# A change to a kernel

A Trainium2 kernel in raw Bass. Each change is traced through the code before it is run; then its result is given, and at the end why.

## The inputs

From the reference program:

~~~python
kernel_name = 'mk_audio_tower_d1_tok_audfeat1024_r4_69e794'
~~~

The reference program's inputs, by name, type and shape:

~~~text
x: float32 [32, 750, 256]
L0_tok_h0: float32 [8]
L0_attn_Wk: float32 [256, 256]
L0_attn_Wr: float32 [256, 256]
L0_attn_Wo: float32 [256, 256]
L0_attn_time_decay: float32 [256]
L0_attn_time_first: float32 [256]
L0_ffn_router_w: float32 [256, 8]
L0_ffn_router_b: float32 [8]
L0_ffn_W1: float32 [8, 256, 1024]
L0_ffn_b1: float32 [8, 1024]
L0_ffn_W2: float32 [8, 1024, 256]
L0_ffn_b2: float32 [8, 256]
~~~

## The kernel

This version passes the check below. Parts that the changes do not touch are left out, as marked.

~~~python
from contextlib import ExitStack
import concourse.bass as bass
from concourse import mybir
ALU = mybir.AluOpType
ACT = mybir.ActivationFunctionType
F32 = mybir.dt.float32
F32R = mybir.dt.float32r
BF16 = mybir.dt.bfloat16
I32 = mybir.dt.int32
U32 = mybir.dt.uint32
AX = mybir.AxisListType
P = 128
B, T_IN, C = 32, 750, 256
# ... lines 14 to 17 left out
NTOK = B * T
PAIRS = B // 2
HC = C // P
SEQ = 2 * HC
TP = T + 1
REST = T - P
# ... lines 24 to 32 left out
PAIR_TOK = 2 * T
E, FF = 8, 1024
FC = FF // P
TS, TH, TQ = 512, 256, 128
R, RH, RQ = TS // P, TH // P, TQ // P
NB, NH, NQ = 20, 8, 7
SMALL = [RH, RH] + [RQ, RH] * (NQ - 1) + [RQ]
SIZES = [R] * (NB - len(SMALL)) + [r for s in SMALL for r in (R, s)]
MAXT = NTOK // TS
REG = NTOK + TS
NT = NB + NH + NQ
# ... lines 44 to 46 left out
ROW = C + 3
# ... lines 48 to 70 left out
    def at(self, per_pair, more=0):
        return self.q * per_pair + more
    def slot_at(self, per_use, more=0):
# ... lines 74 to 77 left out
KNOWN, AHEAD, DEEP = 7, 3, 4
assert KNOWN * PAIR_TOK * 2 > (AHEAD - 1) * TS + E * (TS - 1) and DEEP >= AHEAD
class Tables:
    def __init__(self, nc, ctx):
# ... lines 82 to 98 left out
        assert B1AT + 2 * HC * TS == 4 * NKI * C and B1AT <= SETUP
# ... lines 100 to 114 left out
        self.w_in, self.tid_in, self.x_in = ([sem(f"{n}{s}") for s in range(2)] for n in ("w_in", "tid_in", "x_in"))
class Fetch:
    def __init__(self, pool, tables, ew, rows, lists):
        self.pool, self.tables, self.ew, self.rows_of, self.lists = pool, tables, ew, rows, lists
        self.groups = {n: lists.rearrange("(g r) a -> g (r a)", r=n) for n in (R, RH, RQ)}
# ... lines 120 to 125 left out
    def weights(self, j):
        t = self.tables
        self.pool.indirect_dma_start(t.raw[:, j.s, :], None, self.ew, bass.IndirectOffsetOnAxis(t.idx[:, j.i, 0:1], 0)).then_inc(t.w_in[j.s], 16)
    def tokens(self, j):
        t = self.tables
        self.pool.indirect_dma_start(t.tid[:, j.s, 0:j.r, :].rearrange("p r a -> p (r a)"), None, self.groups[j.r],
                                     bass.IndirectOffsetOnAxis(t.idx[:, j.i, 1:2], 0)).then_inc(t.tid_in[j.s], 16)
    def rows(self, j, blocks, upto=NTOK + 1):
        t = self.tables
        for r in blocks:
            self.pool.indirect_dma_start(t.xg[:, j.s, r, :], None, self.rows_of[0:upto, :],
                                         bass.IndirectOffsetOnAxis(t.tid[:, j.s, r, 0:1], 0)).then_inc(t.x_in[j.s], 16)
def indices(dve, tables, j):
    dve.tensor_copy(tables.idx[:, j.i, :].unsqueeze(1), tables.table[:, bass.ds(j.col, 1), :]).then_inc(tables.idx_ready, 1)
# ... lines 140 to 146 left out
def tokens_to_experts(nc, x, taps, taps_down, wkT, wrT, woT, decay, first, rw, rb, ew, out, rows, lists, tables):
# ... lines 148 to 154 left out
    with ctx:
        wk, wr, wo = sb("wk", [P, HC, C]), sb("wr", [P, HC, C]), sb("wo", [P, HC, C])
# ... lines 157 to 162 left out
        for n in (BAND1, BAND2, K_FIRST * P, K_REST * REST, R * C, LIST // P // FILL * LW, 3 * C):
# ... lines 164 to 166 left out
        nobody, xn = nobody.bitcast(U32), xn.rearrange("p (t c) -> p t c", c=C)
        ident = tables.ident
        before, ones = sb("before", [P, P], BF16), sb("ones", [P, P], BF16)
# ... lines 170 to 194 left out
        h1 = sb("h1", [P, 2, 3, C])
# ... lines 196 to 202 left out
        reach_i, nth_i = sb("reach_i", [P, E, DEEP], I32), sb("nth_i", [P, AHEAD], I32)
        whole, behind = sb("whole", [P, E, DEEP]), sb("behind", [P, AHEAD, E, DEEP])
        at, group = sb("at", [P, AHEAD]), sb("group", [P, AHEAD])
# ... lines 206 to 234 left out
        xt = [conv_ps[:, 512 * k:512 * k + TS] for k in range(HC)]
# ... lines 236 to 240 left out
        def _(sp):
# ... lines 242 to 260 left out
            sp.dma_start(rows[NTOK:NTOK + 1, :], zrow[0:1, 0:ROW]).then_inc(zeroed, 16)
            sp.dma_start(out[NTOK:NTOK + TS, :].rearrange("(p r) c -> p (r c)", p=P),
                         zrow[:, :]).then_inc(zeroed, 16)
            def put(q, dst, src, done):
                sp.dma_start(dst[q.at(PAIR_TOK):q.at(PAIR_TOK, PAIR_TOK), :].rearrange("(t p) c -> p t c", p=P), src).then_inc(done, 16)
# ... lines 266 to 268 left out
            def put_rows(q):
                sp.wait_ge(choice, q.at(N_CHOICE, 11))
                sp.wait_ge(placing, q.at(N_PLACE, 7))
                put(q, rows, xs[:, q.q % XS], rows_stored[q.q % XS])
# ... lines 273 to 289 left out
        def _(pool):
# ... lines 291 to 294 left out
            pool.iota(tables.jcol_i[:, 0:NB], [[1, NB]], base=-AHEAD, channel_multiplier=0).then_inc(iotas, 1)
            pool.iota(tables.jcol_i[:, NB:NB + NH], [[1, NH]], base=0, channel_multiplier=0).then_inc(iotas, 1)
            pool.iota(tables.jcol_i[:, NB + NH:NC], [[1, NQ]], base=0, channel_multiplier=0).then_inc(iotas, 1)
            pool.iota(tables.lim_i[:, :], [[TS, MAXT]], base=TS - TQ + 1, channel_multiplier=0).then_inc(iotas, 1)
            pool.iota(tables.part_i[:, 0:R], [[1, R]], base=0, channel_multiplier=R).then_inc(iotas, 1)
            pool.iota(tables.part_i[:, R:R + 1], [[0, 1]], base=0, channel_multiplier=1).then_inc(iotas, 1)
            pool.iota(reach_i[:, :, :], [[REG, E], [TS, DEEP]], base=TS, channel_multiplier=0).then_inc(iotas, 1)
            pool.iota(nth_i[:, :], [[1, AHEAD]], base=0, channel_multiplier=0).then_inc(iotas, 1)
# ... lines 303 to 315 left out
            fetch, t1 = Fetch(pool, tables, ew, rows, lists), t0.nxt()
            def h_read(words):
                pool.wait_ge(ln2, Pair((words - 1) // (3 * C)).at(N_LN2, 1))
            def first_lists():
                pool.wait_ge(tables.idx_ready, AHEAD)
# ... lines 321 to 324 left out
                h_read(2 * R * ROW + WROW)
                fetch.weights(t0)
            def first_rows(j, blocks):
                for s in range(XS):
                    pool.wait_ge(rows_stored[s], 16 * len(range(s, KNOWN, XS)))
                pool.wait_ge(tables.tid_in[j.s], 16)
                h_read(2 * R * ROW)
                fetch.rows(j, blocks, KNOWN * PAIR_TOK)
            def second_weights():
                h_read(2 * (R * ROW + WROW))
                fetch.weights(t1)
            def body(p0, p1, p2, p3, p4):
# ... lines 337 to 342 left out
                if p4 and p4.q == KNOWN + 2:
                    first_rows(t0, range(3, R))
                    first_rows(t1, range(0, 2))
                if p4 and p4.q == KNOWN + 3:
                    first_rows(t1, range(2, R))
# ... lines 348 to 359 left out
        def _(act):
# ... lines 361 to 364 left out
            def hidden_in(q):
                act.wait_ge(conv_done, q.at(1, 1))
                act.activation(h[:, q.at(3):q.at(3, 3), :], conv_ps[:, 0:3 * C].rearrange("p (t c) -> p t c", c=C),
# ... lines 368 to 373 left out
            def root(q, stats, n, at, var, lv, rs, done):
                act.wait_ge(stats, q.at(n, at))
                act.activation(lv[:, :], var, ACT.Ln, bias=c_eps[:, 0:1]).then_inc(done, 1)
                act.wait_ge(done, q.at(2, 1))
                act.activation(rs[:, :], lv[:, :], ACT.Exp, scale=-0.5).then_inc(done, 1)
# ... lines 379 to 382 left out
            def norm_1(q):
                act.wait_ge(ln1, q.at(N_LN1, N_LN1))
                act.wait_ge(t1_done, q.at(HC))
                for t in range(3):
                    act.activation(xn[:, t, :], tile_of_h(q, t), ACT.Identity,
                                   bias=nb1[:, t:t + 1], scale=rs1[:, t:t + 1]).then_inc(xn_ready, 1)
            def norm_2(q):
                act.wait_ge(ln2, q.at(N_LN2, N_LN2))
                act.wait_ge(rows_stored[q.q % XS], q.q // XS * 16)
                for t in range(3):
                    act.activation(xs[:, q.q % XS, t, 0:C], h1[:, q.s, t, :], ACT.Identity,
                                   bias=nb2[:, t:t + 1], scale=rs2[:, t:t + 1]).then_inc(xn2_ready, 1)
# ... lines 395 to 412 left out
            def decays(q):
                act.wait_ge(diffs, q.at(N_DIFF, 2))
                for n, (sign, bias) in enumerate(((1.0, nw), (-1.0, w))):
                    for k in range(HC):
                        a = slice(2 * k, 2 * k + 2)
                        act.activation(dist[:, n, a, :], dl[:, a, :], ACT.Relu, bias=bias[:, k:k + 1], scale=sign).then_inc(clamped, 1)
# ... lines 419 to 421 left out
            def now(q):
                for k in range(HC):
                    a = slice(2 * k, 2 * k + 2)
                    act.activation(ey[:, a, :], dl[:, a, :], ACT.Exp, bias=u[:, k:k + 1]).then_inc(exps, 1)
# ... lines 426 to 435 left out
            def first_weights(pieces):
                act.wait_ge(tables.w_in[0], 16)
# ... lines 438 to 473 left out
            def drain(p1, p2, p3, p4):
# ... lines 475 to 495 left out
                if p2 and not p1:
                    first_weights(range(3, FC))
# ... lines 498 to 502 left out
        def _(pe):
# ... lines 504 to 513 left out
            for i, (dst, lhs, rhs, s) in enumerate(mats):
                last = pe.matmul(dst, lhs, rhs, start=i == 0 or mats[i - 1][3] != s, stop=i == len(mats) - 1 or mats[i + 1][3] != s)
            last.then_inc(filt_done, 1)
            pe.wait_ge(ready, 2)
            pe.wait_ge(consts, 4)
            def transposes(src, dst, done, k):
                for t in range(3):
                    last = pe.transpose(dst[:, t * P:(t + 1) * P], src[:, t, k * P:(k + 1) * P], ident[:, :])
                last.then_inc(done, 1)
# ... lines 523 to 525 left out
            def conv(q):
# ... lines 527 to 529 left out
                for t in range(3):
                    for n in range(HALF_N):
                        for half, (b, part) in enumerate(thirds[2 * t:2 * t + 2]):
                            if n < len(part):
                                weights, block = part[n]
                                last = pe.matmul(conv_ps[half * REST:(half + 1) * REST, t * C:(t + 1) * C], weights, xin[:, q.s, b, block, :],
                                                 start=n == 0, stop=n == len(part) - 1)
                last.then_inc(conv_done, 1)
            def project(q):
# ... lines 539 to 541 left out
                for t in range(3):
                    for k in range(HC):
                        last = pe.matmul(wo_ps[:, t * C:(t + 1) * C], oT[:, k, t * P:(t + 1) * P], wo[:, k, :], start=k == 0, stop=k == HC - 1)
                last.then_inc(wo_done, 1)
            def kr(q, j):
# ... lines 547 to 550 left out
                for k in range(HC):
                    last = pe.matmul(kr_ps[m][:, 0:PAIR_TOK], (wk, wr)[j // 2][:, k, m * P:(m + 1) * P], xnT[:, k, :],
                                     start=k == 0, stop=k == HC - 1)
                last.then_inc(kr_done, 1)
            def ranks(q):
# ... lines 556 to 561 left out
                for t in range(3):
                    last = pe.matmul(tot_ps, ones[:, :], sel[:, t, :], start=t == 0, stop=t == 2)
                last.then_inc(rank_done, 1)
# ... lines 565 to 574 left out
            def first_rows():
                pe.wait_ge(h_taken, PAIRS)
                pe.wait_ge(tables.x_in[0], 16 * R)
                for k in range(HC):
                    for r in range(R):
                        last = pe.transpose(xt[k][:, r * P:(r + 1) * P], tables.xg[:, 0, r, k * P:(k + 1) * P], ident[:, :])
                    last.then_inc(xt_done, 1)
            def logits(q):
# ... lines 583 to 585 left out
                for t in range(3):
                    for k in range(HC):
                        last = pe.matmul(cnt_ps[:, t * E:(t + 1) * E], x2T[:, k, t * P:(t + 1) * P], rws[:, k, :],
                                         start=k == 0, stop=k == HC - 1)
                last.then_inc(lg_done, 1)
# ... lines 591 to 630 left out
        def _(dve):
# ... lines 632 to 685 left out
            def shift(q, mv, rs, nb, roots, used, done):
                dve.wait_ge(roots, q.at(2, 2))
                dve.wait_ge(used, q.at(3))
                dve.scalar_tensor_tensor(out=nb[:, :], in0=mv[:, :, 0], scalar=-1.0, in1=rs[:, :], op0=ALU.mult, op1=ALU.mult).then_inc(done, 1)
# ... lines 690 to 698 left out
            def difference(q):
# ... lines 700 to 702 left out
                dve.tensor_tensor(dl[:, :, :], kpad[:, q.s, :, 1:TP], pp[:, :, 0:T], ALU.subtract).then_inc(diffs, 1)
# ... lines 704 to 741 left out
            def residual(q):
                dve.wait_ge(wo_done, q.at(1, 1))
                dve.wait_ge(h1_stored[q.s], q.slot_at(16))
                dve.tensor_tensor(h1[:, q.s], wo_ps[:, 0:3 * C].rearrange("p (t c) -> p t c", c=C),
# ... lines 746 to 778 left out
            def margin(q):
                dve.tensor_tensor(dm[:, :], m2[:, :], m1[:, :], ALU.subtract).then_inc(choice, 1)
            def first_expert(q):
                dve.wait_ge(rows_stored[q.q % XS], q.q // XS * 16)
                dve.tensor_scalar(xs[:, q.q % XS, :, C + 2], i1[:, :], float(E), None, ALU.add).then_inc(choice, 1)
# ... lines 784 to 812 left out
            def not_reached():
                dve.wait_ge(early, 2)
                dve.tensor_tensor(behind[:, :, :, :].rearrange("p n e d -> p n (e d)"), flat(found[:, :, :]).unsqueeze(1).to_broadcast([P, AHEAD, E * DEEP]),
                                  nth_i[:, :].unsqueeze(2).to_broadcast([P, AHEAD, E * DEEP]), ALU.is_le).then_inc(early, 1)
# ... lines 817 to 819 left out
            def first_experts():
                dve.wait_ge(early, 3)
                dve.tensor_reduce(ej[:, 0:AHEAD], behind[:, :, :, DEEP - 1], AX.X, ALU.add).then_inc(early, 1)
            def first_groups():
                dve.wait_ge(early, 5)
                dve.tensor_scalar(group[:, :], ej[:, 0:AHEAD], float(REG // R - DEEP * P), part[:, R:R + 1], ALU.mult, ALU.add).then_inc(early, 1)
            def first_weight_rows():
                dve.wait_ge(early, 5)
                dve.tensor_scalar(tables.idx[:, 1:AHEAD + 1, 0], ej[:, 0:AHEAD], float(P), part[:, R:R + 1], ALU.mult, ALU.add).then_inc(tables.idx_ready, 1)
            def first_list_rows():
                dve.wait_ge(early, 6)
                dve.scalar_tensor_tensor(out=tables.idx[:, 1:AHEAD + 1, 1], in0=at[:, :], scalar=float(P), in1=group[:, :],
                                         op0=ALU.mult, op1=ALU.add).then_inc(tables.idx_ready, 1)
            def first_numbers():
                dve.tensor_copy(tables.idx[:, 1:AHEAD + 1, 2], ej[:, 0:AHEAD]).then_inc(tables.idx_ready, 1)
            def taken():
                dve.tensor_scalar(tables.taken[:, 1:E + 1], found[:, :, DEEP - 1], float(AHEAD), None, ALU.min).then_inc(early, 1)
            def taken_each():
                dve.wait_ge(early, 7)
                dve.tensor_tensor(tables.region[:, :], tables.taken[:, 1:E + 1], tables.taken[:, 0:E], ALU.subtract).then_inc(early, 1)
            def region():
                dve.wait_ge(early, 8)
                dve.scalar_tensor_tensor(out=tables.region[:, :], in0=tables.region[:, :], scalar=float(TS), in1=reg[:, :],
                                         op0=ALU.mult, op1=ALU.add).then_inc(early, 1)
            def first_weights(pieces):
# ... lines 845 to 848 left out
                for k in pieces:
                    a = slice(k * PIECE, (k + 1) * PIECE)
                    dve.wait_ge(whi_done, k + 1)
                    dve.tensor_tensor(tables.wlo0[:, a], tables.raw[:, 0, a], tables.whi0[:, a].bitcast(F32), ALU.subtract).then_inc(wlo_done, 1)
            def first_rows():
                for k in range(HC):
                    dve.wait_ge(xhi_done, k + 1)
                    dve.tensor_tensor(tables.xlo0[:, k, :], xt[k], tables.xhi0[:, k, :].bitcast(F32), ALU.subtract).then_inc(xlo_done, 1)
# ... lines 857 to 865 left out
            def first_gate(q):
                placed(q, 4)
                dve.reciprocal(xs[:, q.q % XS, :, C], ed1[:, :]).then_inc(placing, 1)
            def second_gate(q):
                placed(q, 6)
                dve.tensor_tensor(xs[:, q.q % XS, :, C + 1], ed[:, :], xs[:, q.q % XS, :, C], ALU.mult).then_inc(placing, 1)
# ... lines 872 to 985 left out
            def drain(p1, p2, p3, p4):
# ... lines 987 to 1020 left out
                if p3 and not p2:
                    first_weights(range(6, FC))
# ... lines 1023 to 1053 left out
class Tile:
    def __init__(self, n):
        self.n, self.s, self.i = n, n % 2, (n + 1) % 4
        self.r = SIZES[n] if self.exists() else R
        self.col = {R: 0, RH: NB, RQ: NB + NH}[self.r] + SIZES[:max(n, 0)].count(self.r)
    def number(self):
        return self.n
    def first(self):
        return self.n == 0
    def last(self):
        return self.n == NT - 1
    def nxt(self):
        return Tile(self.n + 1)
    def prev(self):
        return Tile(self.n - 1)
    def after(self):
        return Tile(self.n + 2)
    def exists(self):
        return 0 <= self.n < NT
    def ahead(self):
        return {R: FC, RH: 6, RQ: 4}[self.prev().r]
    def own(self):
# ... lines 1076 to 1082 stand in the diff
    def small(self):
# ... lines 1084 to 1089 stand in the diff
        return self.n // 2 * per + more
    def rows_in_slot(self, more=0):
        return 16 * (sum(SIZES[self.s:self.n:2]) + more)
def tiles(eng, body, start=0):
    for n in range(start, NT):
        body(Tile(n))
def experts(nc, ew, b2, out, rows, lists, tables):
    ctx = ExitStack()
    def sb(name, shape, dt=F32):
        return ctx.enter_context(nc.sbuf_tensor(name, shape, dt))
    def ps(name):
        return ctx.enter_context(nc.psum_tensor(name, [P, 512], F32))
    def sem(name):
        return ctx.enter_context(nc.semaphore(name))
    with ctx:
# ... lines 1105 to 1107 left out
        b1, b2s = sb("b1", [P, 2, FC]), sb("b2s", [P, 2, C])
        xhi1, xlo1 = sb("xhi1", [P, HC, TS], F32R), sb("xlo1", [P, HC, TS], F32R)
        xhi, xlo = (tables.xhi0, xhi1), (tables.xlo0, xlo1)
        hid = sb("hid", [P, 2, TS])
        hhi, hlo = sb("hhi", [P, 4, TS], F32R), sb("hlo", [P, 4, TS], F32R)
        ysum, yout = sb("ysum", [P, 2, R, C]), sb("yout", [P, 2, R, C])
        tk, tk2, gA, gB = (sb(n, [P, R]) for n in ("tk", "tk2", "gA", "gB"))
        gate, dest = sb("gate", [P, 4, R]), sb("dest", [P, 4, R], U32)
        acc = [[ps(f"acc{s}{i}") for i in range(R // 2)] for s in range(2)]
        hp = [ps("hp0"), ps("hp1")]
        xt = [ps("xt0"), ps("xt1")]
        idx_ready, w_in, tid_in, x_in, waits_over = tables.idx_ready, tables.w_in, tables.tid_in, tables.x_in, sem("waits_over")
        b2_in, y_sent = ([sem(f"{n}{s}") for s in range(2)] for n in ("b2_in", "y_sent"))
# ... lines 1121 to 1123 left out
        hp_done, hid_done, hhi_done, hlo_done = sem("hp_done"), sem("hid_done"), sem("hhi_done"), sem("hlo_done")
        acc_done, y_taken, y_ready, marks = sem("acc_done"), sem("y_taken"), sem("y_ready"), sem("marks")
# ... lines 1126 to 1128 left out
        ej, table, e_no = tables.ej, tables.table, tables.eid
        cnt, full, rem, r1, r2, r3 = (sb(n, [P, E]) for n in ("cnt", "full", "rem", "r1", "r2", "r3"))
        c_full, room, c_three, three, none = (sb(n, [P, E]) for n in ("c_full", "room", "c_three", "three", "none"))
        odd, c_odd, twos, c_twos, over, given = (sb(n, [P, E]) for n in ("odd", "c_odd", "twos", "c_twos", "over", "given"))
        n_big, n_half, n_quarter = (sb(n, [P, E]) for n in ("n_big", "n_half", "n_quarter"))
        end_big, end_half, end_quarter = (sb(n, [P, E]) for n in ("end_big", "end_half", "end_quarter"))
        left, left2 = sb("left", [P, 1]), sb("left2", [P, 1])
        grp_big, grp_half, grp_quarter = sb("grp_big", [P, E]), sb("grp_half", [P, E]), sb("grp_quarter", [P, E])
        more = sb("more", [P, E, MAXT])
        past, oh, pick = (sb(n, [P, NC, E]) for n in ("past", "oh", "pick"))
        ecl, grp, live, idx_f = (sb(n, [P, NC]) for n in ("ecl", "grp", "live", "idx_f"))
        T0, T1, LAST = Tile(0), Tile(1), Tile(NT - 1)
# ... lines 1141 to 1146 stand in the diff
            fetch = Fetch(pool, tables, ew, rows, lists)
            def end_of_waits():
                pool.sem_inc(waits_over, 1)
            def gather_x(j):
                pool.wait_ge(tid_in[j.s], j.in_slot(16, 16))
                end_of_waits()
                fetch.rows(j, range(j.r), KNOWN * PAIR_TOK if j.number() < AHEAD else NTOK + 1)
            def gather_b2(j):
                pool.indirect_dma_start(b2s[:, j.s, :], None, b2, bass.IndirectOffsetOnAxis(idx[:, j.i, 2:3], 0)).then_inc(b2_in[j.s], 16)
            def first():
                fetch.scatter(Pair(PAIRS - 1))
# ... lines 1158 to 1163 left out
            def body(j):
                a, n, p = j.after(), j.nxt(), j.prev()
                if j.number() == AHEAD - 2:
                    all_listed()
                if a.exists():
                    pool.wait_ge(idx_ready, a.at(1, 1))
                    pool.wait_ge(marks, j.at(N_MARK, N_MARK))
                    pool.wait_ge(x_in[j.s], j.rows_in_slot(j.r))
                    end_of_waits()
                    fetch.tokens(a)
                    if j.own():
                        pool.wait_ge(xt_done, j.at(HC, HC))
                        gather_x(a)
                    pool.wait_ge(wlo_done, j.at(FC, FC))
# ... lines 1178 to 1180 left out
                    if not j.own():
                        pool.wait_ge(xt_done, j.at(HC, HC))
                        gather_x(a)
                if p.exists():
                    pool.wait_ge(y_taken, j.rows())
                    end_of_waits()
                if n.exists():
                    gather_b2(n)
                if p.exists():
                    send(p)
            def send(j):
                pool.wait_ge(y_ready, j.rows(j.r))
                if not j.first():
                    pool.wait_ge(y_sent[1 - j.s], j.prev().rows_in_slot(j.prev().r))
                end_of_waits()
                for r in range(j.r):
                    pool.indirect_dma_start(out[:, :], bass.IndirectOffsetOnAxis(dest[:, j.i, r:r + 1], 0),
                                            yout[:, j.s, r, :], None, compute_op=ALU.add).then_inc(y_sent[j.s], 16)
            def send_last():
                pool.wait_ge(y_sent[1 - LAST.s], LAST.prev().rows_in_slot(LAST.prev().r))
                for r in range(LAST.r):
                    pool.wait_ge(y_ready, LAST.rows(r + 1))
                    end_of_waits()
                    pool.indirect_dma_start(out[:, :], bass.IndirectOffsetOnAxis(dest[:, LAST.i, r:r + 1], 0),
                                            yout[:, LAST.s, r, :], None, compute_op=ALU.add).then_inc(y_sent[LAST.s], 16)
# ... lines 1206 to 1208 left out
            pool.wait_ge(y_sent[LAST.s], LAST.rows_in_slot(LAST.r))
        @block.scalar
        def _(act):
            def x_high(j, k):
                act.wait_ge(xt_done, j.at(HC, k + 1))
                act.activation(xhi[j.s][:, k, 0:j.r * P], xt[k][:, 0:j.r * P], ACT.Copy).then_inc(xhi_done, 1)
            def w_high(j, k):
                a = slice(PIECES[k] * PIECE, (PIECES[k] + 1) * PIECE)
                if PIECES[k] * PIECE >= W2AT and j.prev().prev().exists():
                    act.wait_ge(acc_done, j.prev().at(1))
                act.activation(whi[j.s][:, a], raw[:, j.s, a], ACT.Copy).then_inc(whi_done, 1)
            def gated(j):
                act.wait_ge(marks, j.at(N_MARK, N_MARK))
                act.wait_ge(y_sent[j.s], j.rows_in_slot())
                for r in range(j.r):
                    act.wait_ge(y_taken, j.rows(r + 1))
                    act.activation(yout[:, j.s, r, :], ysum[:, j.s, r, :], ACT.Copy, scale=gate[:, j.i, r:r + 1]).then_inc(y_ready, 1)
# ... lines 1226 to 1252 stand in the diff
        def _(pe):
            def transposes(j):
                pe.wait_ge(x_in[j.s], j.rows_in_slot(j.r))
                pe.wait_ge(xlo_done, j.at(HC))
                for k in range(HC):
                    for r in range(j.r):
# ... lines 1259 to 1305 stand in the diff
            down_last()
        @block.vector
        def _(dve):
            def w_low(j, k):
                a = slice(PIECES[k] * PIECE, (PIECES[k] + 1) * PIECE)
                dve.wait_ge(whi_done, j.at(FC, k + 1))
                dve.tensor_tensor(wlo[j.s][:, a], raw[:, j.s, a], whi[j.s][:, a].bitcast(F32), ALU.subtract).then_inc(wlo_done, 1)
            def x_low(j, k):
                dve.wait_ge(xhi_done, j.at(HC, k + 1))
                dve.tensor_tensor(xlo[j.s][:, k, 0:j.r * P], xt[k][:, 0:j.r * P], xhi[j.s][:, k, 0:j.r * P].bitcast(F32), ALU.subtract).then_inc(xlo_done, 1)
            def bias(j):
                dve.tensor_copy(b1[:, j.s, :], raw[:, j.s, B1AT:WROW]).then_inc(b1_done, 1)
            def mark(j):
                def after(k):
                    dve.wait_ge(marks, j.at(N_MARK, k))
                m = slice(0, j.r)
                e_j = ej[:, bass.ds(j.col, 1)]
                dve.wait_ge(tid_in[j.s], j.in_slot(16, 16))
                dve.wait_ge(x_in[j.s], j.rows_in_slot(j.r))
                after(0)
                dve.scalar_tensor_tensor(out=tk[:, m], in0=tid[:, j.s, m, 0], scalar=-float(NTOK), in1=part[:, m],
                                         op0=ALU.add, op1=ALU.subtract).then_inc(marks, 1)
                dve.scalar_tensor_tensor(out=gA[:, m], in0=xg[:, j.s, m, C + 2], scalar=e_j, in1=xg[:, j.s, m, C],
                                         op0=ALU.is_equal, op1=ALU.mult).then_inc(marks, 1)
                dve.scalar_tensor_tensor(out=gB[:, m], in0=xg[:, j.s, m, C + 2], scalar=e_j, in1=xg[:, j.s, m, C + 1],
                                         op0=ALU.not_equal, op1=ALU.mult).then_inc(marks, 1)
                after(1)
                dve.scalar_tensor_tensor(out=tk2[:, m], in0=tid[:, j.s, m, 0], scalar=float(NTOK), in1=tk[:, m],
                                         op0=ALU.is_lt, op1=ALU.mult).then_inc(marks, 1)
                after(3)
                dve.tensor_tensor(gate[:, j.i, m], gA[:, m], gB[:, m], ALU.add).then_inc(marks, 1)
# ... lines 1337 to 1342 stand in the diff
                if not j.first() and not j.prev().first():
                    dve.wait_ge(y_ready, j.prev().rows())
                for r in range(j.r):
                    dve.tensor_tensor(ysum[:, j.s, r, :], acc_of(j, r), b2s[:, j.s, :], ALU.add).then_inc(y_taken, 1)
            big, half, quarter, rest = slice(AHEAD, NB), slice(NB, NB + NH), slice(NB + NH, NC), slice(AHEAD, NC)
            def over_tiles(a, n):
                return a.unsqueeze(1).to_broadcast([P, n, E])
            def over_experts(a, n):
                return a.unsqueeze(2).to_broadcast([P, n, E])
            def counts():
                dve.wait_ge(tables.placing, N_PLACE * PAIRS)
                dve.tensor_tensor(cnt[:, :], ends[:, :], region[:, :], ALU.subtract).then_inc(tab, 1)
            def reached():
                dve.wait_ge(tab, 1)
                dve.tensor_tensor(more[:, :, :], cnt[:, :].unsqueeze(2).to_broadcast([P, E, MAXT]), lim_i[:, :].unsqueeze(1).to_broadcast([P, E, MAXT]), ALU.is_ge).then_inc(tab, 1)
            def whole_tiles():
                dve.wait_ge(tab, 2)
                dve.tensor_reduce(full[:, :], more[:, :, :], AX.X, ALU.add).then_inc(tab, 1)
            def remainders():
                dve.wait_ge(tab, 3)
                dve.scalar_tensor_tensor(out=rem[:, :], in0=full[:, :], scalar=-float(TS), in1=cnt[:, :], op0=ALU.mult, op1=ALU.add).then_inc(tab, 1)
                dve.tensor_tensor_scan(c_full[:, :], onesE, full[:, :], 0.0, ALU.mult, ALU.add).then_inc(tab, 1)
            def sizes():
# ... lines 1366 to 1369 left out
                dve.tensor_scalar(left[:, :], c_full[:, E - 1:E], -1.0, float(NB - AHEAD), ALU.mult, ALU.add).then_inc(tab, 1)
                dve.tensor_tensor(room[:, :], full[:, :], c_full[:, :], ALU.subtract).then_inc(tab, 1)
            def threes():
                dve.wait_ge(tab, 10)
                dve.tensor_tensor_scan(c_three[:, :], onesE, r3[:, :], 0.0, ALU.mult, ALU.add).then_inc(tab, 1)
                dve.scalar_tensor_tensor(out=n_big[:, :], in0=room[:, :], scalar=float(NB - AHEAD), in1=full[:, :], op0=ALU.add, op1=ALU.min).then_inc(tab, 1)
                dve.tensor_tensor(odd[:, :], r1[:, :], r2[:, :], ALU.subtract).then_inc(tab, 1)
# ... lines 1377 to 1381 left out
            def beyond_big():
                dve.wait_ge(tab, 16)
                dve.tensor_scalar(none[:, :], three[:, :], -1.0, 1.0, ALU.mult, ALU.add).then_inc(tab, 1)
                dve.tensor_tensor(over[:, :], full[:, :], n_big[:, :], ALU.subtract).then_inc(tab, 1)
# ... lines 1386 to 1391 left out
            def pairs_of_rows():
# ... lines 1393 to 1395 left out
                dve.tensor_tensor(grp_big[:, :], n_big[:, :], end_big[:, :], ALU.subtract).then_inc(tab, 1)
            def past_big():
                dve.wait_ge(tab, 25)
                dve.tensor_tensor_scan(c_twos[:, :], onesE, twos[:, :], 0.0, ALU.mult, ALU.add).then_inc(tab, 1)
                dve.tensor_tensor(past[:, big, :], over_experts(jcol[:, big], NB - AHEAD), over_tiles(end_big[:, :], NB - AHEAD), ALU.is_ge).then_inc(tab, 1)
                dve.tensor_scalar(grp_big[:, :], grp_big[:, :], float(P), None, ALU.mult).then_inc(tab, 1)
            def halves_left():
                dve.wait_ge(tab, 28)
                dve.tensor_scalar(left2[:, :], c_twos[:, E - 1:E], -1.0, float(NH), ALU.mult, ALU.add).then_inc(tab, 1)
                dve.tensor_tensor(room[:, :], twos[:, :], c_twos[:, :], ALU.subtract).then_inc(tab, 1)
                dve.scalar_tensor_tensor(out=grp_big[:, :], in0=region[:, :], scalar=1.0 / R, in1=grp_big[:, :], op0=ALU.mult, op1=ALU.add).then_inc(tab, 1)
# ... lines 1407 to 1410 left out
            def twos_served():
                dve.wait_ge(tab, 33)
                dve.tensor_scalar(n_half[:, :], n_half[:, :], 0.0, None, ALU.max).then_inc(tab, 1)
                dve.tensor_tensor(odd[:, :], odd[:, :], given[:, :], ALU.subtract).then_inc(tab, 1)
            def beyond_half():
                dve.wait_ge(tab, 35)
                dve.tensor_tensor(twos[:, :], twos[:, :], n_half[:, :], ALU.subtract).then_inc(tab, 1)
# ... lines 1418 to 1422 left out
            def ends_of_quarter():
                dve.wait_ge(tab, 39)
                dve.tensor_tensor_scan(end_quarter[:, :], onesE, n_quarter[:, :], 0.0, ALU.mult, ALU.add).then_inc(tab, 1)
                dve.tensor_tensor(grp_half[:, :], n_half[:, :], end_half[:, :], ALU.subtract).then_inc(tab, 1)
                dve.tensor_tensor(past[:, half, :], over_experts(jcol[:, half], NH), over_tiles(end_half[:, :], NH), ALU.is_ge).then_inc(tab, 1)
            def past_quarter():
                dve.wait_ge(tab, 42)
                dve.tensor_tensor(past[:, quarter, :], over_experts(jcol[:, quarter], NQ), over_tiles(end_quarter[:, :], NQ), ALU.is_ge).then_inc(tab, 1)
                dve.tensor_tensor(grp_quarter[:, :], n_quarter[:, :], end_quarter[:, :], ALU.subtract).then_inc(tab, 1)
                dve.scalar_tensor_tensor(out=grp_half[:, :], in0=n_big[:, :], scalar=float(TS // TH), in1=grp_half[:, :], op0=ALU.mult, op1=ALU.add).then_inc(tab, 1)
# ... lines 1433 to 1437 left out
            def one_hot():
                dve.wait_ge(tab, 48)
                dve.tensor_tensor(oh[:, rest, :], over_tiles(e_no[:, :], NC - AHEAD), over_experts(ej[:, rest], NC - AHEAD), ALU.is_equal).then_inc(tab, 1)
                dve.scalar_tensor_tensor(out=grp_quarter[:, :], in0=n_big[:, :], scalar=float(TS // TQ), in1=grp_quarter[:, :], op0=ALU.mult, op1=ALU.add).then_inc(tab, 1)
                dve.scalar_tensor_tensor(out=grp_half[:, :], in0=region[:, :], scalar=1.0 / RH, in1=grp_half[:, :], op0=ALU.mult, op1=ALU.add).then_inc(tab, 1)
            def big_picked():
                dve.wait_ge(tab, 51)
                dve.tensor_tensor(pick[:, big, :], oh[:, big, :], over_tiles(grp_big[:, :], NB - AHEAD), ALU.mult).then_inc(tab, 1)
# ... lines 1446 to 1455 left out
            def groups():
# ... lines 1457 to 1459 left out
                dve.tensor_scalar(table[:, rest, 0], ecl[:, rest], float(P), part[:, R:R + 1], ALU.mult, ALU.add).then_inc(tab, 1)
# ... lines 1461 to 1463 left out
            def rows_of_lists():
                dve.wait_ge(tab, 62)
                dve.tensor_scalar(idx_f[:, big], grp[:, big], part[:, R:R + 1], -float(NOGRP), ALU.add, ALU.add).then_inc(tab, 1)
                dve.tensor_scalar(idx_f[:, half], grp[:, half], part[:, R:R + 1], -float(NOGRP_H), ALU.add, ALU.add).then_inc(tab, 1)
                dve.tensor_scalar(idx_f[:, quarter], grp[:, quarter], part[:, R:R + 1], -float(NOGRP_Q), ALU.add, ALU.add).then_inc(tab, 1)
# ... lines 1469 to 1476 left out
            def first_tile():
                def high(c):
                    dve.wait_ge(hid_done, c + 1)
                    dve.tensor_copy(hhi[:, c % 4, :], hid[:, c % 2, :]).then_inc(hhi_done, 1)
                def low(c):
                    dve.wait_ge(hhi_done, c + 1)
                    dve.tensor_tensor(hlo[:, c % 4, :], hid[:, c % 2, :], hhi[:, c % 4, :].bitcast(F32), ALU.subtract).then_inc(hlo_done, 1)
                dve.wait_ge(w_in[0], 16)
                bias(T0)
                mark(T0)
# ... lines 1487 to 1490 left out
                dve.wait_ge(w_in[T1.s], 16)
                bias(T1)
                w_low(T1, 0)
# ... lines 1494 to 1498 left out
                w_low(T1, 1)
# ... lines 1500 to 1504 left out
                w_low(T1, 2)
# ... lines 1506 to 1510 left out
                w_low(T1, 3)
# ... lines 1512 to 1516 left out
                w_low(T1, 4)
# ... lines 1518 to 1522 left out
                w_low(T1, 5)
# ... lines 1524 to 1528 left out
                x_low(T1, 0)
                big_picked()
                w_low(T1, 6)
                half_picked()
                x_low(T1, 1)
                quarter_picked()
                high(7)
                groups()
                low(7)
                groups_of_tiles()
                w_low(T1, 7)
                rows_of_lists()
                live_rows()
                table_done()
                mark(T1)
# ... lines 1544 to 1582 stand in the diff
            dve.wait_ge(y_ready, LAST.prev().rows())
            for r in range(LAST.r):
                dve.wait_ge(acc_done, LAST.at(1, r + 1))
                dve.tensor_tensor(ysum[:, LAST.s, r, :], acc_of(LAST, r), b2s[:, LAST.s, :], ALU.add).then_inc(y_taken, 1)
def audio_tower(nc, x, taps, taps_down, wkT, wrT, woT, decay, first, rw, rb, ew, b2, out):
    rows = nc.dram_tensor("token_rows", (NTOK + 1, ROW), F32, kind="Internal").ap()
    lists = nc.dram_tensor("expert_lists", (LIST, LW), U32, kind="Internal").ap()
    with ExitStack() as ctx:
        tables = Tables(nc, ctx)
        tokens_to_experts(nc, x, taps, taps_down, wkT, wrT, woT, decay, first, rw, rb, ew, out, rows, lists, tables)
        experts(nc, ew, b2, out, rows, lists, tables)
def kernel(x, L0_tok_h0, L0_attn_Wk, L0_attn_Wr, L0_attn_Wo, L0_attn_time_decay, L0_attn_time_first,
# ... lines 1595 to 1601 left out
    w2 = arr(L0_ffn_W2).reshape(E, FC, P, C).transpose(0, 2, 1, 3).reshape(E, P, FC * C)
    b1 = arr(L0_ffn_b1).reshape(E, FC, P).transpose(0, 2, 1)
    ins = {
# ... lines 1605 to 1610 left out
        "ew": np.concatenate([w1, w2, b1], axis=2).reshape(E * P, WROW), "b2": arr(L0_ffn_b2),
# ... lines 1612 to 1617 left out
    out = nc.dram_tensor("out_rows", (NTOK + TS, C), F32, kind="ExternalOutput").ap()
    audio_tower(nc, **args, out=out)
    r = run_bass_kernel_spmd(nc, [arrays], core_ids=[0])
    return r.results[0]["out_rows"][0:NTOK].reshape(B, T, C)
~~~

## The check

Each version is built for the chip and then run in the instruction-level simulator with its race detector on. The run must end, and the outputs must be finite and agree with the reference within bounds. A version can fail by a data race, a semaphore race, a deadlock, NaN or inf, wrong values, a read of memory that it has not written, or a refusal by the build. The simulator fills memory that was never written with NaN and refuses most reads of bytes that still belong to an earlier tile.

## Change 1, to the kernel above

~~~diff
--- before.py
+++ after.py
@@ -1076,7 +1076,7 @@
         return range(self.ahead(), FC)
     def next_pieces(self, c):
         if self.r == RQ:
-            return ((0,), (1,), (), (), (2,), (3,), (), ())[c]
+            return ((0,), (1,), (), (2,), (3,), (), (), ())[c]
         if self.r == RH:
             return ((0,), (1,), (2,), (), (3,), (4,), (5,), ())[c]
         return ((), (0,), (1,), (2,), (3,), (4, 5), (6,), (7,))[c] if self.own() else (c,)
@@ -1084,6 +1084,10 @@
         return self.r < R
     def at(self, per, more=0):
         return self.n * per + more
+    def casts(self, more=0):
+        return sum(2 if r == RQ else FC for r in SIZES[:max(self.n, 0)]) + more
+    def cast_of(self, c):
+        return self.casts(c // 4 + 1 if self.r == RQ else c + 1)
     def rows(self, more=0):
         return sum(SIZES[:self.n]) + more
     def in_slot(self, per, more=0):
@@ -1141,6 +1145,10 @@
         def acc_of(j, r):
             bank, half = (r, 0) if j.last() else (r // 2, r % 2)
             return acc[j.s][bank][:, half * C:(half + 1) * C]
+        def chunk_at(j, c):
+            return (c // 4, slice(c % 4 * P, (c % 4 + 1) * P)) if j.r == RQ else (c % 2, slice(0, j.r * P))
+        def rows_at(j, c, r):
+            return (c // 4, slice(c % 4 * P, (c % 4 + 1) * P)) if j.r == RQ else (c % 4, slice(r * P, (r + 1) * P))
         block = ctx.enter_context(nc.Block(no_gpsimd_drain=True))
         @block.gpsimd
         def _(pool):
@@ -1226,27 +1234,32 @@
             def body(j):
                 n, p = j.nxt(), j.prev()
                 for c in range(FC):
-                    if c == 0:
-                        for k in j.own()[:-2]:
-                            w_high(j, k)
                     act.wait_ge(hp_done, j.at(FC, c + 1))
                     if c == 0:
                         act.wait_ge(b1_done, j.at(1, 1))
-                    if p.exists() or c >= 2:
-                        act.wait_ge(hlo_done, j.at(FC, c - 1))
-                    act.activation(hid[:, c % 2, 0:j.r * P], hp[c % 2][:, 0:j.r * P], ACT.Relu, bias=b1[:, j.s, c:c + 1]).then_inc(hid_done, 1)
+                    if j.r == RQ:
+                        act.wait_ge(hlo_done, j.casts(c // 4 - 1))
+                    elif p.exists() or c >= 2:
+                        act.wait_ge(hlo_done, j.casts(c - 1))
+                    buf, at = chunk_at(j, c)
+                    act.activation(hid[:, buf, at], hp[buf][:, at], ACT.Relu, bias=b1[:, j.s, c:c + 1]).then_inc(hid_done, 1)
                     if c == 0:
-                        for k in j.own()[-2:]:
+                        for k in j.own():
                             w_high(j, k)
                     if n.exists():
                         for k in j.next_pieces(c):
                             act.wait_ge(w_in[n.s], n.in_slot(16, 16))
                             w_high(n, k)
-                    if c == (6 if j.small() else 3) and p.exists():
+                    if c == {R: 3, RH: 6, RQ: 7}[j.r] and p.exists():
                         gated(p)
-                    x_at = 2 if j.small() else 4
-                    if c in (x_at, x_at + 1) and n.exists():
-                        x_high(n, c - x_at)
+                    if j.r == RQ:
+                        if c == 1 and n.exists():
+                            x_high(n, 0)
+                            x_high(n, 1)
+                    else:
+                        x_at = 2 if j.small() else 4
+                        if c in (x_at, x_at + 1) and n.exists():
+                            x_high(n, c - x_at)
             tiles(act, body)
             gated(LAST)
         @block.tensor
@@ -1259,47 +1272,58 @@
                         last = pe.transpose(xt[k][:, r * P:(r + 1) * P], xg[:, j.s, r, k * P:(k + 1) * P], ident[:, :])
                     last.then_inc(xt_done, 1)
             def up(j, c):
-                if j.prev().exists() or c >= 2:
+                if j.r == RQ:
+                    pe.wait_ge(hid_done, j.at(FC, c // 4 - 1))
+                elif c == 0 and j.prev().exists() and j.prev().r == RQ:
+                    pe.wait_ge(hid_done, j.at(FC, -4))
+                elif j.prev().exists() or c >= 2:
                     pe.wait_ge(hid_done, j.at(FC, c - 1))
                 if c == 0:
                     pe.wait_ge(xlo_done, j.at(HC, HC))
                 pe.wait_ge(wlo_done, j.at(FC, 2 + 2 * (c * P // PIECE)))
                 n = 0
+                buf, to = chunk_at(j, c)
                 for k in range(HC):
                     at = k * FF + c * P
                     for w_, x_ in ((whi, xhi), (wlo, xhi), (whi, xlo)):
-                        last = pe.matmul(hp[c % 2][:, 0:j.r * P], w_[j.s][:, at:at + P], x_[j.s][:, k, 0:j.r * P], start=n == 0, stop=n == 3 * HC - 1)
+                        last = pe.matmul(hp[buf][:, to], w_[j.s][:, at:at + P], x_[j.s][:, k, 0:j.r * P], start=n == 0, stop=n == 3 * HC - 1)
                         n += 1
                 last.then_inc(hp_done, 1)
             def down(j, c):
-                pe.wait_ge(hlo_done, j.at(FC, c + 1))
+                pe.wait_ge(hlo_done, j.cast_of(c))
                 pe.wait_ge(wlo_done, j.at(FC, 5 + c * C // PIECE))
                 if c == 0 and j.prev().exists() and j.prev().prev().exists():
                     pe.wait_ge(y_taken, j.prev().rows())
                 at = W2AT + c * C
                 for r in range(j.r):
                     for n, (h_, w_) in enumerate(((hhi, whi), (hhi, wlo), (hlo, whi))):
-                        last = pe.matmul(acc_of(j, r), h_[:, c % 4, r * P:(r + 1) * P], w_[j.s][:, at:at + C],
+                        last = pe.matmul(acc_of(j, r), h_[:, rows_at(j, c, r)[0], rows_at(j, c, r)[1]], w_[j.s][:, at:at + C],
                                          start=c == 0 and n == 0 and (r % 2 == 0 or j.last()), stop=c == FC - 1 and n == 2 and (r % 2 == 1 or r == j.r - 1), skip_group_check=True)
                 if c == FC - 1:
                     last.then_inc(acc_done, 1)
             def body(j):
                 for c in range(FC):
                     up(j, c)
-                    if c >= 2:
+                    if j.prev().exists() and j.prev().r == RQ and c == 0:
+                        for k in range(FC // 2, FC):
+                            down(j.prev(), k)
+                    elif j.prev().exists() and j.prev().r != RQ and c < 2:
+                        down(j.prev(), c + FC - 2)
+                    elif c >= 2 and j.r != RQ:
                         down(j, c - 2)
-                    elif j.prev().exists():
-                        down(j.prev(), c + FC - 2)
                     if c == (1 if j.small() else 3) and j.nxt().exists():
                         transposes(j.nxt())
+                if j.r == RQ:
+                    for k in range(FC // 2):
+                        down(j, k)
             def down_last():
-                pe.wait_ge(hlo_done, LAST.at(FC, FC))
+                pe.wait_ge(hlo_done, LAST.cast_of(FC - 1))
                 pe.wait_ge(wlo_done, LAST.at(FC, FC))
                 for r in range(LAST.r):
-                    for c in (FC - 2, FC - 1):
+                    for c in range(FC // 2, FC):
                         at = W2AT + c * C
                         for n, (h_, w_) in enumerate(((hhi, whi), (hhi, wlo), (hlo, whi))):
-                            last = pe.matmul(acc_of(LAST, r), h_[:, c % 4, r * P:(r + 1) * P], w_[LAST.s][:, at:at + C],
+                            last = pe.matmul(acc_of(LAST, r), h_[:, rows_at(LAST, c, r)[0], rows_at(LAST, c, r)[1]], w_[LAST.s][:, at:at + C],
                                              start=False, stop=c == FC - 1 and n == 2, skip_group_check=True)
                     last.then_inc(acc_done, 1)
             tiles(pe, body)
@@ -1337,6 +1361,11 @@
                 after(4)
                 dve.scalar_tensor_tensor(out=dest[:, j.i, m], in0=tk2[:, m], scalar=float(NTOK), in1=part[:, m],
                                          op0=ALU.add, op1=ALU.add).then_inc(marks, 1)
+            def marks_of(j):
+                if j.number() > AHEAD:
+                    dve.wait_ge(y_ready, j.prev().prev().prev().rows())
+                    dve.wait_ge(y_sent[j.s], j.prev().prev().rows_in_slot())
+                mark(j)
             def sums(j):
                 dve.wait_ge(acc_done, j.at(1, 1))
                 dve.wait_ge(b2_in[j.s], j.in_slot(16, 16))
@@ -1544,39 +1573,58 @@
             def body(j):
                 a, n, p = j.after(), j.nxt(), j.prev()
                 x_at = 3 if j.small() else 5
+                def cast(buf, at, slot, hid_at, done):
+                    dve.wait_ge(hid_done, hid_at)
+                    dve.tensor_copy(hhi[:, slot, at], hid[:, buf, at]).then_inc(hhi_done, 1)
+                    dve.wait_ge(hhi_done, done)
+                    dve.tensor_tensor(hlo[:, slot, at], hid[:, buf, at], hhi[:, slot, at].bitcast(F32), ALU.subtract).then_inc(hlo_done, 1)
+                def begin_next():
+                    dve.wait_ge(w_in[n.s], n.in_slot(16, 16))
+                    dve.wait_ge(hid_done, j.at(FC))
+                    bias(n)
+                def next_index():
+                    if p.exists():
+                        dve.wait_ge(w_in[j.s], j.in_slot(16))
+                        dve.wait_ge(tid_in[j.s], j.in_slot(16))
+                        dve.wait_ge(b2_in[j.s], j.in_slot(16))
+                    indices(dve, tables, a)
+                if j.r == RQ:
+                    if n.exists():
+                        begin_next()
+                        w_low(n, 0)
+                        w_low(n, 1)
+                    if a.exists():
+                        next_index()
+                    if n.exists():
+                        x_low(n, 0)
+                        x_low(n, 1)
+                    cast(0, slice(0, TS), 0, j.at(FC, FC // 2), j.casts(1))
+                    if n.exists():
+                        w_low(n, 2)
+                        w_low(n, 3)
+                    sums(p)
+                    cast(1, slice(0, TS), 1, j.at(FC, FC), j.casts(2))
+                    return
                 for c in range(FC):
+                    cast(c % 2, slice(0, j.r * P), c % 4, j.at(FC, c + 1), j.casts(c + 1))
                     if c == 0:
-                        for k in j.own()[:-2]:
-                            w_low(j, k)
-                    dve.wait_ge(hid_done, j.at(FC, c + 1))
-                    dve.tensor_copy(hhi[:, c % 4, 0:j.r * P], hid[:, c % 2, 0:j.r * P]).then_inc(hhi_done, 1)
-                    dve.wait_ge(hhi_done, j.at(FC, c + 1))
-                    dve.tensor_tensor(hlo[:, c % 4, 0:j.r * P], hid[:, c % 2, 0:j.r * P], hhi[:, c % 4, 0:j.r * P].bitcast(F32), ALU.subtract).then_inc(hlo_done, 1)
-                    if c == 0:
-                        for k in j.own()[-2:]:
+                        for k in j.own():
                             w_low(j, k)
                     if n.exists():
                         for k in j.next_pieces(c):
                             if k == 0:
-                                dve.wait_ge(w_in[n.s], n.in_slot(16, 16))
-                                dve.wait_ge(hid_done, j.at(FC))
-                                bias(n)
+                                begin_next()
                             w_low(n, k)
                     if c == 1 and a.exists():
-                        if p.exists():
-                            dve.wait_ge(w_in[j.s], j.in_slot(16))
-                            dve.wait_ge(tid_in[j.s], j.in_slot(16))
-                            dve.wait_ge(b2_in[j.s], j.in_slot(16))
-                        indices(dve, tables, a)
+                        next_index()
                     if c == (5 if j.small() else 2) and p.exists():
                         sums(p)
                     if c in (x_at, x_at + 1) and n.exists():
                         x_low(n, c - x_at)
-                    if c == 7 and n.exists():
-                        if j.number() >= 3:
-                            dve.wait_ge(y_ready, p.prev().rows())
-                            dve.wait_ge(y_sent[n.s], p.rows_in_slot())
-                        mark(n)
+                    if c == 1 and j.own():
+                        marks_of(j)
+                    if c == 7 and n.exists() and not n.own():
+                        marks_of(n)
             first_tile()
             tiles(dve, body, 1)
             dve.wait_ge(b2_in[LAST.s], LAST.in_slot(16, 16))
~~~

### Trace

1. Hunks in order.
- `next_pieces`: for a one-row-block tile, pieces 2 and 3 move to c = 3, 4.
- `casts`/`cast_of`: new counts for `hhi_done`/`hlo_done`.
- `chunk_at`/`rows_at`: for RQ, four chunks of 128 columns share one buffer or bank (`hid`, `hp`, `hhi`, `hlo`).
- ACT `body`: new waits, slices and places for own weights, `gated` and `x_high`.
- PE `up`, `down`, `body`, `down_last`: new waits, new order, and `hp[buf]`.
- DVE: `marks_of`, `cast`, `begin_next`, `next_index`, and a separate RQ path with two wide casts. Marks move to c = 1 for tiles that own pieces.

2. Tile sizes. `SMALL` has 2 + 12 + 1 = 15 entries, so `SIZES` is five R, then R paired with each small: 35 = NT. Small tiles are even n from 6. The first RQ is n = 10 and `LAST` is 34, RQ, slot 0. Every small tile has R neighbours, so an RQ tile has empty `own()`. The R tile after it owns 4..7, and the one after RH owns 6, 7.

3. Cast counts. Before tile 10 there are ten tiles of 8 casts, so `casts()` = 80. Tile 10 adds 2, giving `T11.casts()` = 82. The DVE RQ path makes exactly two `cast` calls, whose self-waits are `j.casts(1)` = 81 and `j.casts(2)` = 82. Tile 0 uses `c + 1` and 8 increments. The counts agree.

4. Is `hid` reused too early? At tile 10, c < 4, ACT waits `hlo_done` >= 79. That covers tile 9's c = 6, the last user of `hid[:, 0]`. At c >= 4 it waits 80, covering c = 7 in `hid[:, 1]`. In tile 11, c = 0 waits 81 (first wide cast) and c = 1 waits 82. `hid` is ordered.

5. Are `hhi`/`hlo` slots reused too early? Wide cast 0 writes slot 0, last tile 9's chunk 4, read by `down(9, 4)` before `up(9, 7)`. The cast waits `hid_done` 84, which follows later PE work. Slot 1 held chunk 5, read before `up(10, 0)`. Slots 2 and 3 are untouched while `down(9, 6)` and `down(9, 7)` read them. Tile 11's cast into slot 0 depends on `up(11, 0)`, issued after `down(10, 0..3)`. Its cast into slot 1 depends on `up(11, 1)`, issued after `down(10, 4..7)`. The Trainium skill's tensor engine page says matmuls start and complete in program order, so these hold.

6. Now the `hp` banks inside tile 10. Each `ps("hp0")` is [P, 512] fp32, one 2 KiB bank. `chunk_at(10, 0)` is (0, 0:128) and `chunk_at(10, 1)` is (0, 128:256), the same bank. For RQ, `up` waits `pe.wait_ge(hid_done, j.at(FC, c // 4 - 1))`. For c = 0, 1, 2, 3 that is 79 each time, and for c = 4..7 it is 80. Chunk 0 ends with `last.then_inc(hp_done, 1)`, value 81. ACT waits `j.at(FC, c + 1)` = 81 and reads `hp[0][:, 0:128]`. Is anything holding PE's chunk 1 until that read ends?

7. Candidates in order. The `hid_done` wait is 79, already met, while ACT's read raises it to 81. The `xlo_done` wait stands only at c = 0. `wlo_done` is `j.at(FC, 2 + 2 * (c * P // PIECE))`: it concerns tile 10's weights, whose eight pieces tile 9 casts. Between `up(10, 0)` and `up(10, 1)` stands `down(9, 6)`, which waits on tile 9's casts and weights, none depending on ACT's chunk 0 read. From `up(10, 1)` to `up(10, 2)` stand `down(9, 7)` and `transposes(11)`, and `x_in` does not order that read either. Between `up(10, 2)` and `up(10, 3)` PE issues nothing: the RQ branch keeps `down` out of the loop. So PE writes columns 384:512 of `hp[0]` while ACT may read 256:384 of it, on all four quadrants. No wait separates them. The same holds for `hp[1]` at c = 5..7.

8. Do disjoint columns excuse this? The Trainium skill's PSUM page says no: a TensorE write and a ScalarE access in one bank and quadrant collide even at disjoint columns, and guarding must be by bank. In the earlier form `hp[c % 2]` alternated banks and `hid_done` at c - 1 covered the previous reader of that bank. The new wait drops this protection within a group of four. `start=True` on a later chunk clears bits and not data, so finished chunks keep their values. The fault is access overlap, not arithmetic.

9. Next-tile entry. `up(11, 0)` waits `n.at(FC, -4)` = 84, so the bank 0 chunks 0..3 were read, and ACT is then in `hp[1]`. `up(11, 1)` waits 88 before touching bank 1. Ordered.

10. Deadlock in tile 10? DVE starts with `w_low(11, 0)`, `w_low(11, 1)`; ACT supplies them at c = 0, 1. `x_low(11, ·)` needs `x_high` at ACT c = 1, which needs PE's transposes after `up(10, 1)`; none needs the new casts. `cast(0)` needs ACT c = 3. Pieces 2, 3 come at ACT c = 3, 4, and c = 4 waits only 80. `sums(9)` needs `down(9, 7)`, and `gated(9)` at c = 7 follows the activation. The PE's closing `down(10, 0..3)` waits 81. No cycle.

11. Marks. Tile 10 is marked by tile 9 at c = 7, since its `own()` is empty; tile 11 marks itself at c = 1, once. The Pool wait on `marks` in `body(11)` still precedes `fetch.tokens(13)`, protecting `tid` and `xg`. `gated(11)` runs in tile 12. The `y_ready`/`y_sent` counts in `marks_of(j)` equal the old ones shifted by one tile, and `> AHEAD` matches `>= 3` on the predecessor.

12. End. For tile 34, `down` 0..3 run in the body and 4..7 in `down_last` after `cast_of(7)`. The accumulation starts once at c = 0. Eight chunks are covered.

13. Weighing: counts, slots and progress hold. The one fault is the PE write against the ACT read in one `hp` bank, present at every RQ tile and first at tile 10. The forecast is a PSUM bank conflict reported as a race. The residual doubt is whether the detector works by bank or by bytes.

Verdict before the run: it fails with a data race (chance of passing: 14 in 100).

### Result

The version failed with a data race.

~~~text
PsumBankConflict: PSUM bank conflict (core 0): Activation READ(hp0) and the earlier PE WRITE(hp0) both use PSUM bank 4, partitions 0-31, and nothing orders them: the earlier instruction is PE instruction #2259 and engine Activation is only synchronized with PE instructions through #2241.
Prior Instruction I-9882 :  PE Matmult out=[dt.float32@hp0_set+128:[[512, 128], [1, 128]]] in=[dt.float32r@xlo0_set+512:[[1024, 128], [1, 128]], dt.float32r@whi0_set+1152:[[4096, 128], [1, 128]]] start_tensor_calc=False stop_tensor_calc=True tile_size=(128, 128) tile_position=(0, 0)  update:S[hp_done]++1
Current Instruction I-6756 : ACT Activation wait:S[hlo_done]>=79 out=[dt.float32@hid_set:[[1024, 128], [1, 128]]] in=[dt.float32@hp0_set:[[512, 128], [1, 128]], dt.float32@b1_set:[[16, 128], [1, 1]], 1, 0] func=ActivationFunctionType.Relu  update:S[hid_done]++1
~~~

## Trying a fix

Steps 6 to 8 found this. The PE write at `hp0_set+128` is chunk 1; the Activation with `hlo_done>=79` reads chunk 0 at `hp0_set`. PE #2259 lies beyond the synchronized #2241. Alternating `hp[c % 2]` again, guarded by `hid_done` at `c - 1`, separates them while `hid` stays packed.

~~~diff
--- before.py
+++ after.py
@@ -1243,5 +1243,5 @@
                         act.wait_ge(hlo_done, j.casts(c - 1))
                     buf, at = chunk_at(j, c)
-                    act.activation(hid[:, buf, at], hp[buf][:, at], ACT.Relu, bias=b1[:, j.s, c:c + 1]).then_inc(hid_done, 1)
+                    act.activation(hid[:, buf, at], hp[c % 2][:, 0:j.r * P], ACT.Relu, bias=b1[:, j.s, c:c + 1]).then_inc(hid_done, 1)
                     if c == 0:
                         for k in j.own():
@@ -1273,9 +1273,5 @@
                     last.then_inc(xt_done, 1)
             def up(j, c):
-                if j.r == RQ:
-                    pe.wait_ge(hid_done, j.at(FC, c // 4 - 1))
-                elif c == 0 and j.prev().exists() and j.prev().r == RQ:
-                    pe.wait_ge(hid_done, j.at(FC, -4))
-                elif j.prev().exists() or c >= 2:
+                if j.prev().exists() or c >= 2:
                     pe.wait_ge(hid_done, j.at(FC, c - 1))
                 if c == 0:
@@ -1283,9 +1279,8 @@
                 pe.wait_ge(wlo_done, j.at(FC, 2 + 2 * (c * P // PIECE)))
                 n = 0
-                buf, to = chunk_at(j, c)
                 for k in range(HC):
                     at = k * FF + c * P
                     for w_, x_ in ((whi, xhi), (wlo, xhi), (whi, xlo)):
-                        last = pe.matmul(hp[buf][:, to], w_[j.s][:, at:at + P], x_[j.s][:, k, 0:j.r * P], start=n == 0, stop=n == 3 * HC - 1)
+                        last = pe.matmul(hp[c % 2][:, 0:j.r * P], w_[j.s][:, at:at + P], x_[j.s][:, k, 0:j.r * P], start=n == 0, stop=n == 3 * HC - 1)
                         n += 1
                 last.then_inc(hp_done, 1)
~~~

Chunk c now waits until ACT has read chunk c - 2, the previous user of its bank, across tile boundaries too: `up(11, 0)` waits 87, covering chunk 6. The added waits could close a cycle, but ACT's chunks 0 to 3 need only `hlo_done` 79 and 4 to 7 need 80, both from tile 9. Packed `hid` and the wide casts keep their counts. The remaining risk is a second fault in the moved marks or casts, hidden until now. Chance of passing: 86 in 100.

The patched version passed the check.

The pass confirms that `hp[c % 2]` with `hid_done` at `c - 1` removes the conflict with the wide casts in place; the patched version was not run on a chip. It cures the fault, giving up the packed `hp` banks and PE's leave to run more than two chunks ahead of ACT. "need only `hlo_done` 79" is false: chunks also wait `hp_done`, and those from c = 2 stand behind `x_high`'s `xt_done`. No hunk was tested alone.

## Why change 1 failed

The deciding rule is on the Trainium skill's PSUM page: engines must be kept apart per bank and 32-partition quadrant. Before the change, alternating banks and the wait on the chunk before last protected these lines. By that page a TensorE write beside a ScalarE read collides on trn2 even at disjoint columns, with error 1004 and mostly wrong read data. A chip run whose accesses overlap would be harmed (not run).

The trace in hindsight. The forecast was right, and steps 6 to 8 decided it. Step 13's doubt, "whether the detector works by bank or by bytes", is settled: it reports a bank and partitions for disjoint columns. The patched version supports steps 3 to 5, 11 and 12 in the simulator, since those counts and slots are unchanged in it. Step 9's wait of 84 is gone from it. Step 10's order of DVE and ACT work is kept and ran to the end, under stricter PE waits than the failing version had. Step 7 left `PIECE` open.

To carry over. When a change packs several matmul outputs into one PSUM bank that used to alternate, check that each write by TensorE and each access by the reading engine to that bank and quadrant are ordered, one way or the other, whatever columns they touch. A reader may come before the next chunk's write if that write waits for the read, or after it if the read waits for the write.
